# A change to a kernel

A Trainium2 kernel in raw Bass for eight cores. Each change is traced through the code before it is run; then its result is given, and at the end why.

## The inputs

From the reference program:

~~~python
kernel_name = 'mk_prb_d1_jaxref_1024_5dbbf7'
~~~

The reference program's inputs, by name, type and shape, before any split over the cores:

~~~text
L0_attn_x: float32 [32, 2048, 1024]
L0_attn_w_in: float32 [3072, 1024]
L0_attn_w_out: float32 [1024, 1024]
L0_ffn_weight_q: int8 [1024, 1024]
L0_ffn_weight_scale: float32 [1024]
L0_ffn_bias: float32 [1024]
~~~

## The kernel

This version passes the check below. Parts that the changes do not touch are left out, as marked.

~~~python
import numpy as np
import ml_dtypes
import concourse.bass as bass
import concourse.mybir as mybir
from concourse.bass_utils import run_bass_kernel_spmd
from contextlib import ExitStack
F32 = mybir.dt.float32
BF16 = mybir.dt.bfloat16
I8 = mybir.dt.int8
U32 = mybir.dt.uint32
ALU = mybir.AluOpType
AF = mybir.ActivationFunctionType
AX = mybir.AxisListType.X
BF = ml_dtypes.bfloat16
H = 16
E = 1024
TOK = 512
NCORES = 8
SEQ = 2048
SLOPES = [2.0 ** (-(h + 1) * 8.0 / H) for h in range(H)]
MAGIC = 12582912.0
SCALE = 0.125
NE = 7
CENTER = 32.0
NPB = 5
PAIR2 = 3
NXR = 3
ENGS = ("sync", "tensor", "vector", "scalar", "gpsimd")
SEM_OF = {"tensor": "T", "vector": "V", "scalar": "S", "gpsimd": "G"}
TILES = [4, 0, 1, 2, 3]
STEPS = 5
SLOTS = 8
PV_BEAT = {0: 4, 1: 4, 2: 5, 3: 5, 4: 6}
PV_BEAT_ODD = {0: 4, 1: 4, 2: 5, 3: 5, 4: 5}
PER_BLOCK = STEPS * SLOTS
PLAN = [
# ... lines 37 to 46 left out
    [("V", 0, 1), ("V", 0, 2), ("V", 0, 3), None, None],
    [("K", 2, 0), ("Q", 2, 0), ("V", 1, 0), None, None],
    [("K", 3, 0), ("Q", 3, 0), ("V", 1, 1), None, None],
    [("K", 4, 0), ("Q", 4, 0), ("V", 1, 2), None, None],
    [("V", 1, 3), ("K", 5, 0), ("Q", 5, 0), None, None],
    [("K", 6, 0), ("Q", 6, 0), None, None, None],
    [("K", 7, 0), ("Q", 7, 0), None, None, None],
    PLAN[7],
]
XN_LOAD = {(0, 0): 0, (1, 0): 1, (2, 0): 2, (3, 0): 3}
XN_STAT = {(1, 1): 0, (2, 1): 1, (3, 1): 2, (4, 1): 3}
XN_NORM = {(1, 2): 0, (2, 2): 1, (3, 2): 2, (4, 2): 3}
XN_AMAX = {(1, 4): 0, (2, 4): 1, (3, 4): 2, (4, 4): 3}
XN_TURN_DMA = (5, 4)
XN_SCALES = (5, 0)
XR_LOAD_OWN = {(5, 0): 0, (7, 0): 1, (7, 3): 2}
XQ_MAKE_OWN = {(7, 1): 0}
XQ_TURN_OWN = {(7, 3): 0}
XR_LOAD = {(3, 3): 3}
XQ_MAKE = {(0, 2): 1, (1, 3): 2, (4, 2): 3}
XB_MAKE = {(0, 1): 0, (2, 3): 1, (4, 3): 2, (5, 2): 3}
XQ_TURN = {(0, 4): 1, (3, 2): 2, (4, 4): 3}
FROWS_AT = (2, 0)
LAST_SLOT = [("FO", 0, 0), ("FO", 0, 1), ("FO", 1, 0), ("FO", 1, 1), ("FO", 2, 0)]
END_PLAN = {(0, 0): ("F", 2, 1), (0, 2): ("F", 3, 0), (0, 3): ("F", 3, 1), (0, 4): ("P", 0, 0),
            (1, 0): ("P", 0, 1), (1, 1): ("P", 1, 0), (1, 2): ("P", 1, 1), (1, 3): ("P", 2, 0),
            (1, 4): ("P", 2, 1), (2, 0): ("P", 3, 0), (2, 1): ("P", 3, 1)}
LAST_LOAD = {(0, 1): 0, (0, 2): 1, (5, 0): 2, (6, 3): 3}
LAST_MAKE = {(4, 4): 0, (5, 3): 1, (6, 4): 2, (7, 2): 3}
LAST_TURN = {(5, 2): 0, (6, 3): 1, (7, 2): 2, (7, 4): 3}
LAST_BIAS = {(5, 2): 0, (6, 1): 1, (7, 1): 2}
END_BIAS = (0, 0)
FIRST_NORM = {(1, 0): 0, (1, 1): 1, (1, 2): 2, (1, 3): 3}
FIRST_TURN = {(1, 4): 0, (2, 0): 1, (2, 1): 2, (2, 2): 3}
FIRST_WEIGHTS = {(2, 4): (8, 9, 10, 11, 12, 13, 14, 15)}
FIRST_MEAN = {(2, 0): 0, (2, 1): 1, (2, 2): 2, (2, 3): 3}
FIRST_AMAX = {(0, 1): 0, (0, 2): 1, (0, 3): 2, (0, 4): 3}
FIRST_SCALES = (1, 0)
SECOND_LOAD = {(0, 3): 0, (0, 4): 1, (2, 3): 2, (3, 0): 3}
SECOND_STAT = {(1, 4): 0, (2, 1): 1, (3, 3): 2, (4, 1): 3}
SECOND_NORM = {(2, 0): 0, (2, 2): 1, (3, 4): 2, (4, 2): 3}
SECOND_AMAX = {(2, 2): 0, (2, 4): 1, (4, 0): 2, (4, 4): 3}
def _split3(x):
    out = []
    rest = np.asarray(x, np.float64)
    for _ in range(3):
        part = rest.astype(np.float32).astype(BF)
        out.append(part)
        rest = rest - part.astype(np.float64)
    return out
def _host_constants():
    c = {}
    c["ident"] = np.eye(128, dtype=BF)
    jj = np.arange(128)[None, :]
    pp = np.arange(128)[:, None]
    tri = np.zeros((128, 256), BF)
    tri[:, 0:128] = np.where(jj > pp, 0.0, 1.0).astype(BF)
    tri[:, 128:256] = np.where(jj < pp, 0.0, 1.0).astype(BF)
    c["tri"] = tri
    pos = np.arange(512, dtype=np.float64)
    er = np.zeros((2, NE, 2, PAIR2, 512), BF)
    for h in range(2 * PAIR2):
        s8 = 8.0 * SLOPES[h]
        keys = _split3(-s8 * (pos + CENTER + 256.0))
        for slot in range(2):
            sign = 1.0 if slot == 0 else -1.0
            off = _split3(np.full(512, sign * s8 * 256.0))
            rows = [np.full(512, s8).astype(BF)] + keys + off
            for r in range(NE):
                er[h % 2, r, slot, h // 2] = rows[r]
    c["erows"] = er.reshape(2, NE, 2 * PAIR2 * 512)
    kb = np.zeros((128, H - 2 * PAIR2, 8), np.float32)
# ... lines 119 to 125 left out
    for v, (qrow, sign) in enumerate([(np.zeros(512, BF), 1.0), (q, -1.0), (q, 1.0)]):
        rows = [qrow] + [one] * 3 + [(one * BF(sign)).astype(BF)] * 3
        for r in range(NE):
            fr[v, r, :] = rows[r][None, :]
    c["frows"] = fr.reshape(3, NE, 1024)
    return c
class Prog:
    def __init__(self, sem_names):
        self.ops = {e: [] for e in ENGS}
        self.cnt = {s: 0 for s in sem_names}
    def op(self, eng, fn, waits=(), inc=True):
        sem = SEM_OF[eng] if inc else None
        self.ops[eng].append((fn, list(waits), sem, 1))
        if sem is None:
            return None
        self.cnt[sem] += 1
        return (sem, self.cnt[sem])
    def dma(self, eng, dst, src, sem, waits=()):
        self.ops[eng].append((lambda e, d=dst, s=src: e.dma_start(out=d, in_=s), list(waits), sem, 16))
        self.cnt[sem] += 16
        return (sem, self.cnt[sem])
    def turn(self, dst, src, sem, waits=()):
        self.ops["sync"].append((lambda e, d=dst, s=src: e.dma_start_transpose(d, s), list(waits), sem, 16))
        self.cnt[sem] += 16
        return (sem, self.cnt[sem])
    def emit(self, block, sems):
        for eng_name in ENGS:
            ops_list = self.ops[eng_name]
            deco = {"sync": block.sync, "tensor": block.tensor, "vector": block.vector,
                    "scalar": block.scalar, "gpsimd": block.gpsimd}[eng_name]
            def body(eng, ops_list=ops_list):
                seen = {}
                for fn, waits, sem, amt in ops_list:
                    for (s, v) in waits:
                        if v > seen.get(s, 0):
                            eng.wait_ge(sems[s], v)
                            seen[s] = v
                    inst = fn(eng)
                    if sem is not None:
                        inst.then_inc(sems[sem], amt)
            deco(body)
def build_nc(n_seq=4, n_blk=4):
    nc = bass.Bass("TRN2", target_bir_lowering=False)
    NT = n_seq * n_blk
    def dram(name, shape, dt, kind="ExternalInput"):
        return nc.dram_tensor(name, shape, dt, kind=kind).ap()
    xh = dram("x", [NT * TOK, E], F32)
    outh = dram("out", [NT * TOK, E], F32, "ExternalOutput")
    w2h = dram("w2", [16, 128, 1024], F32)
    wvh = dram("wv", [2, 128, 4096], F32)
# ... lines 176 to 185 left out
    with ExitStack() as ctx:
        def sb(name, shape, dt):
            return ctx.enter_context(nc.sbuf_tensor(name, shape, dt))
        wv_sb = sb("wv_sb", [128, 2 * 8 * 512], BF16)
        wout_sb = sb("wout_sb", [128, 8 * 1024], BF16)
        wq_sb = sb("wq_sb", [128, 8 * 1024], BF16)
# ... lines 192 to 195 left out
        tri_sb = sb("tri_sb", [128, 256], BF16)
        xpre = [sb(f"xpre{i}", [128, 1024], F32) for i in range(2)]
        xn = [sb(f"xn{i}", [128, 1024], BF16) for i in range(4)]
        xres = [sb(f"xres{i}", [128, 1024], F32) for i in range(3)]
        xqt = sb("xqt", [128, 512], F32)
        xq = sb("xq", [128, 1024], BF16)
        xqfm = [sb(f"xqfm{i}", [128, 1024], BF16) for i in range(2)]
        xnfm = [sb(f"xnfm{i}", [128, 8 * 512], BF16) for i in range(2)]
        qa = sb("qa", [128, 4 * 512], BF16)
        qb = sb("qb", [128, 4 * 512], BF16)
# ... lines 206 to 212 left out
        ofm = [sb(f"ofm{i}", [128, 8 * 512], BF16) for i in range(2)]
        rbuf = sb("r", [128, 512], F32)
        ubuf = [sb(f"u{i}", [128, 512], F32) for i in range(4)]
        small = sb("small", [128, 126], F32)
        small_at = 0
        def cut(n, w):
            nonlocal small_at
            o = small_at
            small_at += n * w
            return [small[:, o + i * w:o + (i + 1) * w] for i in range(n)]
        stbn = cut(4, 12)
        mv = cut(4, 2)
        veps = cut(4, 1)
        negm = cut(3, 4)
        rstd = cut(3, 4)
        amx = cut(2, 4)
        xs = cut(3, 4)
        rxs = cut(1, 4)[0]
        alpha = cut(3, 4)
        mhalf = cut(1, 1)[0]
        nmr = cut(1, 4)[0]
        def ps(name, cols):
            return ctx.enter_context(nc.psum_tensor(name, [128, cols], F32))
        sc = [ps(f"sc{i}", 1024) for i in range(2)]
        oa = ps("oa", 512)
        ob = ps("ob", 512)
        dn = [ps(f"dn{i}", 512) for i in range(2)]
        dma_sems = (["TN", "TQ0", "TQ1", "C", "CK", "CI", "CW", "CB", "XS2", "XS3", "WV0", "WV1", "WO", "WQ", "EA", "EB", "FA", "FB"]
                    + [f"W{i}" for i in range(4)] + [f"WB{i}" for i in range(16)] + [f"WG{i}" for i in range(4)] + [f"WS{i}" for i in range(4)]
                    + [f"XP{i}" for i in range(2)] + [f"XR{i}" for i in range(NXR)]
                    + [f"ST{i}" for i in range(8)])
        sem_names = ["T", "V", "S", "G"] + dma_sems
        sems = {s: ctx.enter_context(nc.semaphore(s)) for s in sem_names}
        P = Prog(sem_names)
        def kslot(h, slot, c0, w):
            t = ka if h % 2 == 0 else kb
            o = (slot * PAIR2 + h // 2) * 512 + c0
            return t[:, o:o + w]
        def k2slot(p, slot):
            o = (slot * (8 - PAIR2) + p - PAIR2) * 512
            return k2[:, o:o + 512]
        def q2tile(p):
            return q2[:, 512 * (p % 2):512 * (p % 2) + 512]
        def qtile(h, buf, c0, w):
            t = qa if h % 2 == 0 else qb
            return t[:, buf * 512 + c0:buf * 512 + c0 + w]
        def vlhs(h, slot, tc):
            o = ((slot * 4 + tc) * 8 + h // 2) * 192
            return vst[:, o:o + 128] if h % 2 == 0 else vst[:, o + 64:o + 192]
        def vdst(slot, tc, half):
            o = ((slot * 4 + tc) * 8 + half * 4) * 192
            v = vst[:, o:o + 768].rearrange("p (a h d) -> p a h d", a=4, h=3)
            return v[:, :, 0:3:2, :]
        def rows_of(t, tc):
            r = t * TOK + tc * 128
            return slice(r, r + 128)
        dn_free = [[], []]
        dn_next = 0
        sc_free = [[], []]
        o_free = []
        p_free = [[] for _ in range(NPB)]
        r_free = []
        u_free = [[] for _ in range(8)]
        wqk_free = [[] for _ in range(4)]
        wb_free = [[], []]
        wqk_ready = {}
        w2bf_done = {}
        k_done = {}
        q_done = {}
        v_done = {}
        k_seen = {}
        q_seen = {}
        v_seen = {}
        f_ready = {}
        ofm_done = {}
        ofm_free = [[], []]
        xnfm_ready = {}
        xnfm_free = [[], []]
        xpre_ready = {}
        xpre_free = [[], []]
        xn_ready = {}
        xn_free = [[] for _ in range(4)]
        xres_ready = {}
        xres_free = [[] for _ in range(NXR)]
        xb_ready = {}
        xq_ready = {}
        xq_free = []
        xqt_free = []
        xqfm_ready = {}
        xqfm_free = [[], []]
        stats = {}
        u_ready = {}
        sc_done = {}
# ... lines 306 to 310 left out
        after = []
        last_adds = []
        def xsrc(t, tc):
            return xpre[tc % 2] if t > 0 or tc < 2 else xres[tc - 2]
        ci_tok = P.dma("sync", ident_sb[:, :], identh, "CI")
        for tc in range(4):
            xpre_ready[(0, tc)] = P.dma("sync", xsrc(0, tc)[:, :], xh[rows_of(0, tc), :],
                                        f"XP{tc}" if tc < 2 else f"XS{tc}")
        z = []
        for t_, r0, r1 in [(ka, 64, 128), (kb, 0, 64)]:
            z.append(P.op("scalar", lambda e, a=t_, r0=r0, r1=r1: e.memzero(a[r0:r1, :])))
        for t_, r0, r1 in [(qa, 64, 128), (qb, 0, 64)]:
            z.append(P.op("scalar", lambda e, a=t_, r0=r0, r1=r1: e.memzero(a[r0:r1, :])))
        e_tok = [P.dma("sync", ka[64:64 + NE, :], erowh[0], "EA", waits=[z[0]]),
                 P.dma("sync", kb[0:NE, :], erowh[1], "EB", waits=[z[1]])]
        def load_frows(buf, variant, waits):
            a = P.dma("sync", qa[64:64 + NE, buf * 512:buf * 512 + 1024], frowh[variant], "FA", waits=waits)
            b = P.dma("sync", qb[0:NE, buf * 512:buf * 512 + 1024], frowh[variant], "FB")
            return [a, b]
        f_odd = load_frows(2, 2, [z[2], z[3]])
        f_even = load_frows(0, 0, f_odd)
        for buf in range(2):
            f_ready[buf] = f_even
            f_ready[2 + buf] = f_odd
        c_tok = P.dma("sync", tri_sb[:, :], trih, "C")
        kb_tok = P.dma("sync", kbias_sb[:, :], kbiash, "CK")
        late_c = {}
        def load_late_constants():
            late_c["wsb"] = P.dma("sync", wsb_sb[:, :], wsbh, "CW")
            late_c["biasb"] = P.dma("sync", biasb_sb[:, :], biasbh, "CB")
        QK = [(k, p) for p in range(8) for k in ("K", "Q")]
        def fc_of(seq):
            kind, p = QK[seq % 16]
            return 8 + p if kind == "K" else p
        def wtile(seq):
            if seq < 16:
                t_ = wq_sb if seq < 8 else wout_sb
                return t_[:, 1024 * (seq % 8):1024 * (seq % 8) + 1024]
            return wqk[seq % 4][:, :]
        def load_first(seq, waits=()):
            wqk_ready[seq] = P.dma("gpsimd", wtile(seq), w2h[fc_of(seq)], f"WB{seq}", waits=waits)
        def load_wqk(seq):
            if not 16 <= seq < 16 * NT:
                return
            i = seq % 4
            if seq < 32:
                waits = wqk_free[i] + ([w2bf_done[seq - 4]] if seq >= 20 else [])
                wqk_ready[seq] = P.dma("gpsimd", wqk[i][:, :], w2h[fc_of(seq)], f"WG{i}", waits=waits)
            else:
                waits = list(wqk_free[i])
                if seq < 48:
                    waits += [w2bf_done[seq - 16], w2bf_done[28 + i]]
                wqk_ready[seq] = P.dma("sync", wqk[i][:, :], w2bf[fc_of(seq)], f"W{i}", waits=waits)
        def store_wqk(seq):
            if 16 <= seq < 32:
                w2bf_done[seq] = P.dma("sync", w2bf[fc_of(seq)], wqk[seq % 4][:, :], f"WS{seq % 4}",
                                       waits=[wqk_ready[seq]])
# ... lines 368 to 373 left out
        def load_wv0():
            wv_tok.append(P.dma("gpsimd", wv_sb[:, 0:4096], wvh[0], "WV0"))
        def set_ones():
            vones = vst[:, :].rearrange("p (a c) -> p a c", c=192)[:, :, 64:128]
            ones_tok.append(P.op("gpsimd", lambda e: e.memset(vones, 1.0)))
        def load_wv1():
            wv_tok.append(P.dma("gpsimd", wv_sb[:, 4096:8192], wvh[1], "WV1"))
        def load_wq():
            late_w["wq"] = P.dma("gpsimd", wq_sb[:, :], wqh, "WQ", waits=wb_free[0])
        def load_wout():
            late_w["wout"] = P.dma("gpsimd", wout_sb[:, :], wouth, "WO", waits=wb_free[1] + xnfm_ready[1])
        def xn_load(t, tc):
            if (t, tc) not in xpre_ready:
                i = tc % 2
                xpre_ready[(t, tc)] = P.dma("sync", xpre[i][:, :], xh[rows_of(t, tc), :], f"XP{i}",
                                            waits=xpre_free[i])
        def xn_stat(t, tc):
            i, g = tc % 4, t % 3
            x = xsrc(t, tc)
            P.op("vector", lambda e: e.bn_stats(out=stbn[i][:, 0:6], in_=x[:, 0:512]),
                 waits=[xpre_ready[(t, tc)]], inc=False)
            v = P.op("vector", lambda e: e.bn_stats(out=stbn[i][:, 6:12], in_=x[:, 512:1024]))
            v = P.op("vector", lambda e: e.bn_aggr(out=mv[i][:, :], in_=stbn[i][:, :]), waits=[v])
            n = P.op("gpsimd", lambda e: e.tensor_scalar(
                out=negm[g][:, tc:tc + 1], in0=mv[i][:, 0:1], scalar1=-1.0, scalar2=0.0,
                op0=ALU.mult, op1=ALU.add), waits=[v])
            d = P.op("gpsimd", lambda e: e.tensor_scalar(
                out=x[:, :], in0=x[:, :], scalar1=negm[g][:, tc:tc + 1], scalar2=1.0,
                op0=ALU.add, op1=ALU.mult), waits=[n])
            stats[("d", t, tc)] = d
            ve = P.op("gpsimd", lambda e: e.tensor_scalar(
                out=veps[i][:, :], in0=mv[i][:, 1:2], scalar1=1e-5, scalar2=1.0,
                op0=ALU.add, op1=ALU.mult))
            stats[("rstd", t, tc)] = P.op("gpsimd", lambda e: e.tensor_tensor(
                out=rstd[g][:, tc:tc + 1], in0=veps[i][:, :], in1=mhalf[:, :], op=ALU.pow),
                waits=[ve, g_half])
        def xn_first(tc):
            x = xsrc(0, tc)
            P.op("vector", lambda e: e.bn_stats(out=stbn[tc][:, 0:6], in_=x[:, 0:512]),
                 waits=[xpre_ready[(0, tc)]], inc=False)
            v = P.op("vector", lambda e: e.bn_stats(out=stbn[tc][:, 6:12], in_=x[:, 512:1024]))
            v = P.op("vector", lambda e: e.bn_aggr(out=mv[tc][:, :], in_=stbn[tc][:, :]), waits=[v])
            ve = P.op("gpsimd", lambda e: e.tensor_scalar(
                out=veps[tc][:, :], in0=mv[tc][:, 1:2], scalar1=1e-5, scalar2=1.0,
                op0=ALU.add, op1=ALU.mult), waits=[v])
            n = P.op("gpsimd", lambda e: e.tensor_scalar(
                out=negm[0][:, tc:tc + 1], in0=mv[tc][:, 0:1], scalar1=-1.0, scalar2=0.0,
                op0=ALU.mult, op1=ALU.add))
            r = P.op("gpsimd", lambda e: e.tensor_tensor(
                out=rstd[0][:, tc:tc + 1], in0=veps[tc][:, :], in1=mhalf[:, :], op=ALU.pow),
                waits=[ve, g_half])
            m = P.op("gpsimd", lambda e: e.tensor_tensor(
                out=nmr[:, tc:tc + 1], in0=negm[0][:, tc:tc + 1], in1=rstd[0][:, tc:tc + 1], op=ALU.mult),
                waits=[n, r])
            stats[("n", tc)] = n
            stats[("rstd", 0, tc)] = r
            xn_ready[(0, tc)] = P.op("scalar", lambda e: e.activation(
                out=xn[tc][:, :], in_=x[:, :], func=AF.Identity, bias=nmr[:, tc:tc + 1],
                scale=rstd[0][:, tc:tc + 1]), waits=[m])
        def xn_less_mean(tc):
            x = xsrc(0, tc)
            stats[("d", 0, tc)] = P.op("gpsimd", lambda e: e.tensor_scalar(
                out=x[:, :], in0=x[:, :], scalar1=negm[0][:, tc:tc + 1], scalar2=1.0,
                op0=ALU.add, op1=ALU.mult), waits=[stats[("n", tc)], xn_ready[(0, tc)]])
        def xn_norm(t, tc):
            i, g = tc % 4, t % 3
            x = xsrc(t, tc)
            tok = P.op("gpsimd", lambda e: e.tensor_scalar(
                out=xn[tc][:, :], in0=x[:, :], scalar1=rstd[g][:, tc:tc + 1], scalar2=1.0,
                op0=ALU.mult, op1=ALU.mult),
                waits=[stats[("rstd", t, tc)], stats[("d", t, tc)]] + xn_free[tc])
            xn_ready[(t, tc)] = tok
        def xn_amax(t, tc):
            i, g = tc % 4, t % 3
            x = xsrc(t, tc)
            tok = P.op("vector", lambda e: e.tensor_reduce(
                out=amx[t % 2][:, tc:tc + 1], in_=x[:, :], axis=AX, op=ALU.max,
                apply_absolute_value=True), waits=[stats[("d", t, tc)]])
            if t == 0 and tc >= 2:
                xres_free[tc - 2][:] = [tok, xn_ready[(t, tc)]]
            else:
                xpre_free[tc % 2][:] = [tok, xn_ready[(t, tc)]]
            stats[("amx", t, tc)] = tok
        def xn_scales(t):
            g = t % 3
            v = P.op("vector", lambda e: e.tensor_tensor(
                out=rxs[:, :], in0=amx[t % 2][:, :], in1=rstd[g][:, :], op=ALU.mult),
                waits=[stats[("rstd", t, 3)], stats[("amx", t, 3)]])
            v = P.op("vector", lambda e: e.tensor_scalar(
                out=xs[g][:, :], in0=rxs[:, :], scalar1=1e-6, scalar2=1.0 / 127.0,
                op0=ALU.max, op1=ALU.mult), waits=[v])
            v = P.op("vector", lambda e: e.reciprocal(out=rxs[:, :], in_=xs[g][:, :]), waits=[v])
            v = P.op("vector", lambda e: e.tensor_tensor(
                out=alpha[g][:, :], in0=rxs[:, :], in1=rstd[g][:, :], op=ALU.mult), waits=[v])
            stats[("alpha", t)] = v
        def turn(src, ready):
            nonlocal dn_next
            b = dn_next % 2
            dn_next += 1
            bank = dn[b][:, :].bitcast(BF16)
            tok = None
            for ec in range(8):
                tok = P.op("tensor", lambda e, ec=ec: e.transpose(
                    bank[:, 128 * ec:128 * (ec + 1)], src[:, 128 * ec:128 * (ec + 1)], ident_sb[:, :]),
                    waits=(ready + [ci_tok] + dn_free[b]) if ec == 0 else (), inc=(ec == 7))
            return b, bank, tok
        def xn_turn_dma(t):
            for tc in range(4):
                dst = xnfm[t % 2][:, :].rearrange("p (a b) -> p a b", b=512)[:, :, 128 * tc:128 * (tc + 1)]
                tok = P.turn(dst, xn[tc][:, :], "TN", [xn_ready[(t, tc)]] + xnfm_free[t % 2])
            for tc in range(4):
                xn_free[tc] = [tok]
            xnfm_ready[t] = [tok]
        def xn_turn(t, tc):
            b, bank, tok = turn(xn[tc], [xn_ready[(t, tc)]])
            xn_free[tc] = [tok]
            def evac():
                dst = xnfm[t % 2][:, :].rearrange("p (a b) -> p a b", b=512)[:, :, 128 * tc:128 * (tc + 1)]
                src = bank.rearrange("p (a b) -> p a b", a=8)
                if tc == 3:
                    s = P.op("scalar", lambda e: e.copy(out=dst, in_=src), waits=[tok])
                else:
                    s = P.op("vector", lambda e: e.tensor_copy(out=dst, in_=src), waits=[tok])
                dn_free[b] = [s]
                xnfm_ready.setdefault(t, []).append(s)
            after.append(evac)
        def xres_of(t, tc):
            if t == NT - 1 and tc < 2:
                return xpre[tc], xpre_free[tc], f"XP{tc}"
            i = (4 * t + (tc - 2 if t == NT - 1 else tc)) % NXR
            return xres[i], xres_free[i], f"XR{i}"
        def xr_load(t, tc):
            buf, free, sem = xres_of(t, tc)
            xres_ready[(t, tc)] = P.dma("sync", buf[:, :], xh[rows_of(t, tc), :], sem, waits=free)
        def xq_make(t, tc):
            buf, g = xres_of(t, tc)[0], t % 3
            for hf in range(2):
                cols = slice(512 * hf, 512 * hf + 512)
                a = P.op("gpsimd", lambda e, cols=cols: e.tensor_scalar(
                    out=xqt[:, :], in0=buf[:, cols], scalar1=negm[g][:, tc:tc + 1],
                    scalar2=alpha[g][:, tc:tc + 1], op0=ALU.add, op1=ALU.mult),
                    waits=[xres_ready[(t, tc)], stats[("alpha", t)]] + xqt_free)
                v = P.op("gpsimd", lambda e: e.tensor_scalar(
                    out=xqt[:, :], in0=xqt[:, :], scalar1=1.0, scalar2=MAGIC,
                    op0=ALU.mult, op1=ALU.add), waits=[a])
                v = P.op("gpsimd", lambda e, cols=cols: e.tensor_scalar(
                    out=xq[:, cols], in0=xqt[:, :], scalar1=1.0, scalar2=-MAGIC,
                    op0=ALU.mult, op1=ALU.add), waits=[v] + xq_free)
                xqt_free[:] = [v]
            xq_ready[(t, tc)] = v
            stats[("taken", t, tc)] = a
        def xq_bias(t, tc):
            buf = xres_of(t, tc)[0]
            for q in range(4):
                cols = slice(256 * q, 256 * q + 256)
                xb_ready[(t, tc)] = P.op("gpsimd", lambda e, cols=cols: e.tensor_tensor(
                    out=buf[:, cols], in0=buf[:, cols], in1=biasb_sb[:, cols], op=ALU.add),
                    waits=[late_c["biasb"], stats[("taken", t, tc)]])
        def xq_turn(t, tc):
            dst = xqfm[tc % 2][:, :].rearrange("p (a b) -> p a b", a=8)
            tok = P.turn(dst, xq[:, :], f"TQ{tc % 2}", [xq_ready[(t, tc)]] + xqfm_free[tc % 2])
            xq_free[:] = [tok]
            xqfm_ready[(t, tc)] = tok
        def group(n, lhs, rhs, waits):
            nonlocal dn_next
            b = dn_next % 2
            dn_next += 1
            tok = None
            for k in range(n):
                tok = P.op("tensor", lambda e, k=k: e.matmul(
                    out=dn[b][:, :], lhsT=lhs(k), rhs=rhs(k), start=(k == 0), stop=(k == n - 1)),
                    waits=(waits + dn_free[b]) if k == 0 else (), inc=(k == n - 1))
            return b, tok
        def group_kq(kind, t, p):
            seq = 16 * t + QK.index((kind, p))
            w = wtile(seq)
            b, tok = group(8, lambda k: w[:, 128 * k:128 * (k + 1)],
                           lambda k: xnfm[t % 2][:, 512 * k:512 * (k + 1)],
                           [wqk_ready[seq]] + xnfm_ready[t])
            if seq >= 16:
                wqk_free[seq % 4] = [tok]
            else:
                wb_free[seq // 8] = [tok]
            xnfm_free[t % 2] = [tok]
            store_wqk(seq + 2)
            if seq + 4 >= 32:
                load_wqk(seq + 4)
            def evac():
                if 20 <= seq + 4 < 32:
                    load_wqk(seq + 4)
                if p >= PAIR2:
                    if kind == "K":
                        dst, old = k2slot(p, t % 2), k_seen.get((t % 2, p), [])
                    else:
                        dst, old = q2tile(p), q_seen.get(("q2", p % 2), [])
                    v = P.op("vector", lambda e: e.tensor_copy(out=dst, in_=dn[b][:, :]), waits=[tok] + old)
                    dn_free[b] = [v]
                    (k_done if kind == "K" else q_done)[(t, p)] = [v]
                    return
                if kind == "K":
                    o = ((t % 2) * PAIR2 + p) * 512
                    da, db = ka[0:64, o:o + 512], kb[64:128, o:o + 512]
                    old = k_seen.get((t % 2, p), [])
                else:
                    buf = 2 * (t % 2) + p % 2
                    da, db = qa[0:64, buf * 512:buf * 512 + 512], qb[64:128, buf * 512:buf * 512 + 512]
                    old = q_seen.get(buf, [])
                s = P.op("scalar", lambda e: e.copy(out=da, in_=dn[b][0:64, :]), waits=[tok] + old)
                v = P.op("vector", lambda e: e.tensor_copy(out=db, in_=dn[b][64:128, :]), waits=[tok] + old)
                dn_free[b] = [s, v]
                (k_done if kind == "K" else q_done)[(t, p)] = [s, v]
            after.append(evac)
        def group_v(t, half, tc):
            b, tok = group(8, lambda k: xnfm[t % 2][:, 512 * k + 128 * tc:512 * k + 128 * (tc + 1)],
                           lambda k: wv_sb[:, 4096 * half + 512 * k:4096 * half + 512 * (k + 1)],
                           [wv_tok[half]] + xnfm_ready[t])
            xnfm_free[t % 2] = [tok]
            def evac():
                old = v_seen.get((t % 2, half), [])
                s2 = P.op("scalar", lambda e: e.copy(
                    out=vdst(t % 2, tc, half), in_=dn[b][:, :].rearrange("p (a h d) -> p a h d", a=4, h=2)),
                    waits=[tok] + old)
                dn_free[b] = [s2]
                v_done[(t, half)] = s2
            after.append(evac)
        def u_of(t, tc, half):
            i = 2 * tc + half
            if t == NT - 1 and tc >= 2:
                return i, xn[i - 4][:, :].bitcast(F32)
            return i % 4, ubuf[i % 4][:, :]
        def group_f(t, tc, half):
            b, tok = group(8, lambda k: xqfm[tc % 2][:, 128 * k:128 * (k + 1)],
                           lambda k: wq_sb[:, 1024 * k + 512 * half:1024 * k + 512 * (half + 1)],
                           [xqfm_ready[(t, tc)], late_w["wq"]])
            xqfm_free[tc % 2] = [tok]
            ui, u = u_of(t, tc, half)
            g = t % 3
            cols = slice(512 * half, 512 * half + 512)
            def evac():
                v = P.op("vector", lambda e: e.scalar_tensor_tensor(
                    out=u[:, :], in0=dn[b][:, :], scalar=xs[g][:, tc:tc + 1],
                    in1=wsb_sb[:, cols], op0=ALU.mult, op1=ALU.mult),
                    waits=(xn_free[ui - 4] if ui >= 4 else []) + [tok, late_c["wsb"]] + u_free[ui])
                dn_free[b] = [v]
                u_ready[(t, tc, half)] = v
                if t == NT - 1:
                    last_adds.append((t, tc, half))
            after.append(evac)
        def add_rows(t, tc, half, ready):
            _, u = u_of(t, tc, half)
            buf, free, _ = xres_of(t, tc)
            for q in range(2):
                a = P.op("gpsimd", lambda e, q=q: e.tensor_tensor(
                    out=u[:, 256 * q:256 * q + 256], in0=u[:, 256 * q:256 * q + 256],
                    in1=buf[:, 512 * half + 256 * q:512 * half + 256 * q + 256], op=ALU.add),
                    waits=[ready, xb_ready[(t, tc)]])
            free[:] = [a]
            return a
        def group_p(t, tc, half):
            of = ofm[t % 2]
            b, tok = group(8, lambda k: of[:, 512 * k + 128 * tc:512 * k + 128 * (tc + 1)],
                           lambda k: wout_sb[:, 1024 * k + 512 * half:1024 * k + 512 * (half + 1)],
                           [ofm_done[(t, 7)], late_w["wout"]])
            ofm_free[t % 2] = [tok]
            ui, u = u_of(t, tc, half)
            cols = slice(512 * half, 512 * half + 512)
            def evac():
                v = P.op("vector", lambda e: e.tensor_tensor(
                    out=u[:, :], in0=dn[b][:, :], in1=u[:, :], op=ALU.add),
                    waits=[tok, u_ready[(t, tc, half)]])
                dn_free[b] = [v]
                a = v if t == NT - 1 else add_rows(t, tc, half, v)
                st = P.dma("sync", outh[rows_of(t, tc), 512 * half:512 * half + 512], u[:, :],
                           f"ST{ui}", waits=[a])
                u_free[ui] = [st]
            after.append(evac)
        def dense(t, item):
# ... lines 651 to 653 left out
            if kind in ("K", "Q", "V"):
                if 0 <= t < NT:
                    group_v(t, a, c) if kind == "V" else group_kq(kind, t, a)
            elif kind in ("K+", "Q+", "V+"):
                if t + 1 < NT:
                    group_v(t + 1, a, c) if kind == "V+" else group_kq(kind[0], t + 1, a)
            elif kind == "FO":
# ... lines 661 to 663 left out
        def parts(t, j):
            first = t % n_blk == 0
            if j == 4:
                return [(4, 0, 512)]
            if j == 3:
                return [] if first else [(3, 0, 512)]
            cut = 128 * (j + 1)
            return ([] if first else [(j, 0, cut)]) + [(j + 5, cut, 512)]
        def key_of(t, c):
            return (t % 2, c - 4) if c >= 4 else ((t - 1) % 2, c)
        def scores(b, t, p, j):
            todo = parts(t, j)
            if not todo:
                return
            buf = 2 * (t % 2) + p % 2
            waits = (sc_free[b % 2] + k_done[(t, p)] + q_done[(t, p)] + f_ready[buf] + e_tok)
            tok = None
            for hp in range(2):
                h = 2 * p + hp
                for (c, c0, c1) in todo:
                    slot, tc = key_of(t, c)
                    last = hp == 1 and c == todo[-1][0]
                    tok = P.op("tensor", lambda e, h=h, slot=slot, tc=tc, c0=c0, c1=c1, hp=hp: e.matmul(
                        out=sc[b % 2][:, 512 * hp + c0:512 * hp + c1],
                        lhsT=kslot(h, slot, 128 * tc, 128), rhs=qtile(h, buf, c0, c1 - c0),
                        start=True, stop=True), waits=waits, inc=last)
                    waits = ()
            sc_done[b] = tok
            q_seen[buf] = [tok]
            for slot in range(2):
                k_seen[(slot, p)] = [tok]
        def scores2(b, t, p, j):
# ... lines 696 to 702 left out
            for (c, c0, c1) in todo:
                slot, tc = key_of(t, c)
                for hp in range(2):
                    r = slice(64 * hp, 64 * hp + 64)
                    tok = P.op("tensor", lambda e, r=r, slot=slot, tc=tc, c0=c0, c1=c1, hp=hp: e.matmul(
                        out=sc[b % 2][:, 512 * hp + c0:512 * hp + c1],
# ... lines 709 to 731 left out
        def exps(b, t, j):
            todo = parts(t, j)
            if not todo:
                return
            c0 = todo[0][1]
            pt = pbuf[b % NPB][:, :].rearrange("p (h c) -> p h c", h=2)[:, :, c0:512]
            st = sc[b % 2][:, :].rearrange("p (h c) -> p h c", h=2)[:, :, c0:512]
            exp_done[b] = P.op("scalar", lambda e: e.activation(out=pt, in_=st, func=AF.Exp, scale=SCALE),
                               waits=[sc_done[b]] + p_free[b % NPB])
            sc_free[b % 2] = [exp_done[b]]
# ... lines 742 to 781 left out
        def den(t, p, tok):
            r = rbuf
            P.op("scalar", lambda e: e.activation(out=r[0:64, :], in_=oa[64:128, :], func=AF.Ln),
                 waits=[tok] + r_free, inc=False)
            s = P.op("scalar", lambda e: e.activation(out=r[64:128, :], in_=ob[0:64, :], func=AF.Ln))
            return P.op("scalar", lambda e: e.activation(out=r[:, :], in_=r[:, :], func=AF.Exp, scale=-1.0),
                        waits=[s])
        def norm(t, p, tok):
            r = rbuf
            dst = ofm[t % 2]
            old = ofm_free[t % 2] if p == 0 else []
            P.op("vector", lambda e: e.tensor_tensor(
                out=dst[0:64, 512 * p:512 * (p + 1)], in0=oa[0:64, :], in1=r[0:64, :], op=ALU.mult),
                waits=[tok] + old, inc=False)
            v = P.op("vector", lambda e: e.tensor_tensor(
                out=dst[64:128, 512 * p:512 * (p + 1)], in0=ob[64:128, :], in1=r[64:128, :], op=ALU.mult))
            o_free[:] = [v]
            r_free[:] = [v]
            ofm_done[(t, p)] = v
        last_mask = None
        for t in range(-1, NT + 1):
            for slot in range(SLOTS):
                for i in range(STEPS):
                    b = PER_BLOCK * (t + 1) + STEPS * slot + i
                    at = (slot, i)
                    own = 0 <= t < NT
                    j = TILES[i]
                    halves = own and slot >= PAIR2
# ... lines 810 to 828 left out
                    if own:
# ... lines 830 to 835 left out
                        if j in n_tiles:
                            beat = b - i + (PV_BEAT_ODD if halves and slot % 2 else PV_BEAT)[i]
                            pv_plan.setdefault(beat, []).append((b, t, slot, j, j == n_tiles[-1]))
                    if t == NT:
                        if at in END_PLAN:
                            dense(t, END_PLAN[at])
                    else:
                        dense(t, LAST_SLOT[i] if t == NT - 1 and slot == 7 else (PLAN_0 if t == 0 else PLAN)[slot][i])
                    if 0 < t + 1 < NT and at == XN_TURN_DMA:
                        xn_turn_dma(t + 1)
                    if t + 1 == 0 and at in FIRST_TURN:
                        xn_turn(0, FIRST_TURN[at])
                    load_at, make_at, turn_at = (
                        (LAST_LOAD, LAST_MAKE, LAST_TURN) if t == NT - 1
                        else (XR_LOAD_OWN, XQ_MAKE_OWN, XQ_TURN_OWN))
                    if own and at in turn_at:
                        xq_turn(t, turn_at[at])
                    if 0 <= t - 1 < NT - 1 and at in XQ_TURN:
                        xq_turn(t - 1, XQ_TURN[at])
                    for (bp, tp, pp, jp, lastp) in pv_plan.pop(b, []):
# ... lines 856 to 859 left out
                    if t + 1 == 0:
# ... lines 861 to 875 left out
                        if at in FIRST_MEAN:
                            xn_less_mean(FIRST_MEAN[at])
                    elif t + 1 < NT:
                        load, stat, norm_at, amax, scales_at = (
                            (SECOND_LOAD, SECOND_STAT, SECOND_NORM, SECOND_AMAX, XN_SCALES) if t == 0
# ... lines 881 to 884 left out
                            xn_scales(0)
                        if at in load:
                            xn_load(t + 1, load[at])
                        if at in stat:
                            xn_stat(t + 1, stat[at])
                        if at in norm_at:
                            xn_norm(t + 1, norm_at[at])
                        if at in amax:
                            xn_amax(t + 1, amax[at])
                        if at == scales_at:
                            xn_scales(t + 1)
                    if own and at in load_at:
                        xr_load(t, load_at[at])
                    if own and at in make_at:
                        xq_make(t, make_at[at])
                    if 0 <= t - 1 < NT - 1:
                        if at in XR_LOAD:
                            xr_load(t - 1, XR_LOAD[at])
                        if at in XQ_MAKE:
                            xq_make(t - 1, XQ_MAKE[at])
                        if at in XB_MAKE:
                            xq_bias(t - 1, XB_MAKE[at])
                    for item in [k for k in last_adds if (k[0], k[1]) in xb_ready]:
                        last_adds.remove(item)
                        u_ready[item] = add_rows(*item, u_ready[item])
                    if t == NT - 1 and at in LAST_BIAS:
                        xq_bias(t, LAST_BIAS[at])
                    if t == NT and at == END_BIAS:
                        xq_bias(t - 1, 3)
                    if t == 0 and at == (1, 0):
                        for seq in range(16, 20):
                            load_wqk(seq)
                    if t == 0 and at == (2, 0):
                        load_late_constants()
                    if t == 0 and at == (3, 1):
                        load_wq()
                    if t == 0 and at == (7, 2):
                        load_wout()
                    if own and at == FROWS_AT and t % 2 == 1 and t + 1 < NT:
                        fr = load_frows(0, 0 if (t + 1) % n_blk == 0 else 1, q_seen[0] + q_seen[1])
                        f_ready[0] = f_ready[1] = fr
        for f in after:
            f()
        P.ops["sync"].append((lambda e: e.nop(), [(s, P.cnt[s]) for s in dma_sems if P.cnt[s]], None, 1))
        block = ctx.enter_context(nc.Block())
        P.emit(block, sems)
    return nc
def _shard_inputs(L0_attn_x, L0_attn_w_in, L0_attn_w_out, L0_ffn_weight_q,
                  L0_ffn_weight_scale, L0_ffn_bias, n_seq=4, n_cores=NCORES):
    x = np.ascontiguousarray(np.asarray(L0_attn_x, np.float32))
    w_in = np.asarray(L0_attn_w_in, np.float32)
    w_out = np.asarray(L0_attn_w_out, np.float32)
    wq = np.asarray(L0_ffn_weight_q, np.int8)
    ws = np.asarray(L0_ffn_weight_scale, np.float32)
    bi = np.asarray(L0_ffn_bias, np.float32)
    w_inT = np.ascontiguousarray(w_in.T)
# ... lines 941 to 956 left out
def kernel(L0_attn_x, L0_attn_w_in, L0_attn_w_out, L0_ffn_weight_q,
           L0_ffn_weight_scale, L0_ffn_bias):
    in_maps = _shard_inputs(L0_attn_x, L0_attn_w_in, L0_attn_w_out,
                            L0_ffn_weight_q, L0_ffn_weight_scale, L0_ffn_bias)
    nc = build_nc(n_seq=4, n_blk=4)
    res = run_bass_kernel_spmd(nc, in_maps, core_ids=list(range(NCORES)))
    out = np.concatenate([r["out"].reshape(4, SEQ, E) for r in res.results], axis=0)
    return np.ascontiguousarray(out.astype(np.float32))
~~~

## The check

Each version is built for the chip and then run in the instruction-level simulator with its race detector on. The run must end, and the outputs must be finite and agree with the reference within bounds. A version can fail by a data race, a semaphore race, a deadlock, NaN or inf, wrong values, a read of memory that it has not written, or a refusal by the build. The simulator fills memory that was never written with NaN and refuses most reads of bytes that still belong to an earlier tile. The race detector takes semaphore waits and drains, with what follows from them, as order. Queue order serves between TensorE's matmuls and transposes, except in the row-tile case below; on another engine it does not order a compute instruction's write after an earlier compute instruction's read, whatever the distance. It also counts as data races, when nothing orders them, two engines on one PSUM bank and 32-partition quadrant, reads included; two matmuls from different row tiles of one tiling mode into one bank and quadrant; and two Pool instructions in which different Q7 cores both read or both write the same 16 partitions, the cores being counted from each operand's start partition. A wait on an engine's compute instruction covers its earlier compute instructions. Most reads of SBUF or PSUM bytes last written under another tensor's name are refused, padding included.

## Change 1, to the kernel above

~~~diff
--- before.py
+++ after.py
@@ -71,11 +71,10 @@
 END_PLAN = {(0, 0): ("F", 2, 1), (0, 2): ("F", 3, 0), (0, 3): ("F", 3, 1), (0, 4): ("P", 0, 0),
             (1, 0): ("P", 0, 1), (1, 1): ("P", 1, 0), (1, 2): ("P", 1, 1), (1, 3): ("P", 2, 0),
             (1, 4): ("P", 2, 1), (2, 0): ("P", 3, 0), (2, 1): ("P", 3, 1)}
-LAST_LOAD = {(0, 1): 0, (0, 2): 1, (5, 0): 2, (6, 3): 3}
-LAST_MAKE = {(4, 4): 0, (5, 3): 1, (6, 4): 2, (7, 2): 3}
-LAST_TURN = {(5, 2): 0, (6, 3): 1, (7, 2): 2, (7, 4): 3}
-LAST_BIAS = {(5, 2): 0, (6, 1): 1, (7, 1): 2}
-END_BIAS = (0, 0)
+LAST_LOAD = {(0, 1): 0, (0, 2): 1, (1, 3): 2, (1, 4): 3}
+LAST_MAKE = {(3, 4): 0, (4, 4): 1, (5, 4): 2, (6, 3): 3}
+LAST_TURN = {(4, 2): 0, (5, 2): 1, (6, 2): 2, (7, 1): 3}
+LAST_BIAS = {(4, 3): 0, (5, 2): 1, (6, 1): 2, (7, 1): 3}
 FIRST_NORM = {(1, 0): 0, (1, 1): 1, (1, 2): 2, (1, 3): 3}
 FIRST_TURN = {(1, 4): 0, (2, 0): 1, (2, 1): 2, (2, 2): 3}
 FIRST_WEIGHTS = {(2, 4): (8, 9, 10, 11, 12, 13, 14, 15)}
@@ -237,7 +236,7 @@
         oa = ps("oa", 512)
         ob = ps("ob", 512)
         dn = [ps(f"dn{i}", 512) for i in range(2)]
-        dma_sems = (["TN", "TQ0", "TQ1", "C", "CK", "CI", "CW", "CB", "XS2", "XS3", "WV0", "WV1", "WO", "WQ", "EA", "EB", "FA", "FB"]
+        dma_sems = (["TN", "TQ0", "TQ1", "TL0", "TL1", "TL2", "TL3", "C", "CK", "CI", "CW", "CB", "XS2", "XS3", "WV0", "WV1", "WO", "WQ", "EA", "EB", "FA", "FB"]
                     + [f"W{i}" for i in range(4)] + [f"WB{i}" for i in range(16)] + [f"WG{i}" for i in range(4)] + [f"WS{i}" for i in range(4)]
                     + [f"XP{i}" for i in range(2)] + [f"XR{i}" for i in range(NXR)]
                     + [f"ST{i}" for i in range(8)])
@@ -275,6 +274,7 @@
         u_free = [[] for _ in range(8)]
         wqk_free = [[] for _ in range(4)]
         wb_free = [[], []]
+        wv_free = [[], []]
         wqk_ready = {}
         w2bf_done = {}
         k_done = {}
@@ -498,14 +498,38 @@
                 xnfm_ready.setdefault(t, []).append(s)
             after.append(evac)
         def xres_of(t, tc):
-            if t == NT - 1 and tc < 2:
-                return xpre[tc], xpre_free[tc], f"XP{tc}"
-            i = (4 * t + (tc - 2 if t == NT - 1 else tc)) % NXR
+            if t == NT - 1:
+                if tc < 2:
+                    return xpre[tc], xpre_free[tc], f"XP{tc}"
+                return wv_sb[:, 2048 * (tc - 2):2048 * (tc - 1)].bitcast(F32), wv_free[0], f"XS{tc}"
+            i = (4 * t + tc) % NXR
             return xres[i], xres_free[i], f"XR{i}"
         def xr_load(t, tc):
             buf, free, sem = xres_of(t, tc)
             xres_ready[(t, tc)] = P.dma("sync", buf[:, :], xh[rows_of(t, tc), :], sem, waits=free)
+        def xqfm_of(t, tc):
+            if t == NT - 1:
+                return wv_sb[:, 4096 + 1024 * tc:5120 + 1024 * tc], wv_free[1]
+            return xqfm[tc % 2][:, :], xqfm_free[tc % 2]
+        def xq_make_last(tc):
+            t = NT - 1
+            buf, g = xres_of(t, tc)[0], t % 3
+            for hf in range(2):
+                cols = slice(512 * hf, 512 * hf + 512)
+                tmp = xn[hf][:, :].bitcast(F32)
+                a = P.op("vector", lambda e, cols=cols, tmp=tmp: e.tensor_scalar(
+                    out=tmp, in0=buf[:, cols], scalar1=negm[g][:, tc:tc + 1],
+                    scalar2=alpha[g][:, tc:tc + 1], op0=ALU.add, op1=ALU.mult),
+                    waits=[xres_ready[(t, tc)], stats[("alpha", t)]] + xn_free[hf] + xnfm_free[NT % 2])
+                v = P.op("vector", lambda e, hf=hf, tmp=tmp: e.tensor_scalar(
+                    out=xnfm[NT % 2][:, 1024 * tc + 512 * hf:1024 * tc + 512 * hf + 512], in0=tmp,
+                    scalar1=MAGIC, scalar2=MAGIC, op0=ALU.add, op1=ALU.subtract), waits=[a])
+            xq_ready[(t, tc)] = v
+            stats[("taken", t, tc)] = a
         def xq_make(t, tc):
+            if t == NT - 1:
+                xq_make_last(tc)
+                return
             buf, g = xres_of(t, tc)[0], t % 3
             for hf in range(2):
                 cols = slice(512 * hf, 512 * hf + 512)
@@ -530,9 +554,13 @@
                     out=buf[:, cols], in0=buf[:, cols], in1=biasb_sb[:, cols], op=ALU.add),
                     waits=[late_c["biasb"], stats[("taken", t, tc)]])
         def xq_turn(t, tc):
-            dst = xqfm[tc % 2][:, :].rearrange("p (a b) -> p a b", a=8)
-            tok = P.turn(dst, xq[:, :], f"TQ{tc % 2}", [xq_ready[(t, tc)]] + xqfm_free[tc % 2])
-            xq_free[:] = [tok]
+            dst, free = xqfm_of(t, tc)
+            dst = dst.rearrange("p (a b) -> p a b", a=8)
+            src = xnfm[NT % 2][:, 1024 * tc:1024 * tc + 1024] if t == NT - 1 else xq[:, :]
+            tok = P.turn(dst, src, f"TL{tc}" if t == NT - 1 else f"TQ{tc % 2}",
+                         [xq_ready[(t, tc)]] + free)
+            if t < NT - 1:
+                xq_free[:] = [tok]
             xqfm_ready[(t, tc)] = tok
         def group(n, lhs, rhs, waits):
             nonlocal dn_next
@@ -588,6 +616,7 @@
                            lambda k: wv_sb[:, 4096 * half + 512 * k:4096 * half + 512 * (k + 1)],
                            [wv_tok[half]] + xnfm_ready[t])
             xnfm_free[t % 2] = [tok]
+            wv_free[half][:] = [tok]
             def evac():
                 old = v_seen.get((t % 2, half), [])
                 s2 = P.op("scalar", lambda e: e.copy(
@@ -602,10 +631,12 @@
                 return i, xn[i - 4][:, :].bitcast(F32)
             return i % 4, ubuf[i % 4][:, :]
         def group_f(t, tc, half):
-            b, tok = group(8, lambda k: xqfm[tc % 2][:, 128 * k:128 * (k + 1)],
+            rows, free = xqfm_of(t, tc)
+            b, tok = group(8, lambda k: rows[:, 128 * k:128 * (k + 1)],
                            lambda k: wq_sb[:, 1024 * k + 512 * half:1024 * k + 512 * (half + 1)],
                            [xqfm_ready[(t, tc)], late_w["wq"]])
-            xqfm_free[tc % 2] = [tok]
+            if t < NT - 1:
+                free[:] = [tok]
             ui, u = u_of(t, tc, half)
             g = t % 3
             cols = slice(512 * half, 512 * half + 512)
@@ -909,8 +940,6 @@
                         u_ready[item] = add_rows(*item, u_ready[item])
                     if t == NT - 1 and at in LAST_BIAS:
                         xq_bias(t, LAST_BIAS[at])
-                    if t == NT and at == END_BIAS:
-                        xq_bias(t - 1, 3)
                     if t == 0 and at == (1, 0):
                         for seq in range(16, 20):
                             load_wqk(seq)
~~~

### Trace

**Step 1. Hunks.**
- LAST_* tables: block 15 loads, makes, transposes and biases move earlier; END_BIAS goes.
- dma_sems gains TL0..TL3, making 67 names (4 engine + 63 DMA).
- wv_free is added, one list per half.
- xres_of: block 15 rows 2 and 3 live in wv_sb columns 0:2048 and 2048:4096 as F32, on XS2/XS3.
- xqfm_of: block 15 transposes land in wv_sb columns 4096+1024*tc.
- xq_make_last: runs on vector, temporaries xn[0]/xn[1], output xnfm[0].
- xq_turn: sources xnfm[0] for block 15, increments TL{tc}.
- group_v records wv_free; group_f reads through xqfm_of.
- The END_BIAS call is removed.

NT = 16, so the last block is t = 15, and NT % 2 = 0 while t % 2 = 1.

**Step 2. Bounds and shapes.** wv_sb has 8192 columns. tc = 3 gives 7168:8192 for the transpose and 2048:4096 for the residual. 2048 bf16 columns are 1024 F32 columns, which matches the row load with no cast, so the sync queue may carry it. tmp is xn[hf] viewed as [128,512] F32, the view u_of already takes. Output columns 1024*3+512+512 = 4096 fit xnfm. The transpose source and destination are 2-byte data in SBUF. No new SBUF tensor is allocated. 67 semaphores stay below the 256 on the core, of which some are reserved.

**Step 3. Is wv_sb half 0 free when rows 2 and 3 are loaded?** The loads are at (1,3) and (1,4) of t = 15 with `waits=free`, that is wv_free[0], the T token of the last V half 0 group emitted. Would a V half 0 group come later? PLAN's general rows are left out. Printed lines bound it: pair 0's PV for i = 3 (j = 2, whose new tile is c = 7, token chunk 3) is planned at slot start + 5 = (1,0), so chunk 3 of half 0 has to be issued by then. PLAN_0 has it in row 0. V+ items at t = 15 fail `t + 1 < NT`. The T token covers earlier matmuls, and those waited on wv_tok, so the original weight load is ordered too.

**Step 4. Is half 1 free at the first transpose?** xq_turn(15,0) is at (4,2) and waits on wv_free[1]. Half 1 serves pairs 4..7. Pair 4's PV of chunk 3 is at (5,0), which alone would permit a V group as late as (4,4). PLAN_0 puts ("V",1,3) at (4,0). The general table is not printed. PLAN_0 takes three items per row in rows 0 to 4 and two in rows 5 and 6, leaving 2*5 + 3*2 = 16 places, exactly the 8 F and 8 P items. Dense items are emitted before the turn. No printed line puts a V half 1 group of block 15 after it; this remains the least visible point.

**Step 5. The temporaries on vector.** The first op writes xn[0], the second reads it with `waits=[a]`. For the next tc, the write of xn[0] lists only xres_ready, alpha, xn_free and xnfm_free, no token of the earlier reader. Does queue order have to serve? For tc = 0 the order is a0, v0, a1, v1. v1 waits for a1's V count, and a wait on a1 covers v0. So v0 is complete before anything issued after v1, including a0 of tc = 1. For xn[1]: v0 of tc = 1 waits for a0 of tc = 1, which covers v1 of tc = 0, ahead of a1 of tc = 1. Two buffers with these waits order every reuse, through tc = 3.

**Step 6. First use of xn[0]/xn[1].** xn_turn_dma(15) at t = 14 (5,4) sets xn_free[0..3] to the last TN token. The full count covers all four transposes, and each waited on its xn_ready, so the gpsimd writes are ordered before vector's.

**Step 7. xn reused as u.** u_of(15,2,0) is xn[0], first written by the evacuation of FO 2 0 at (7,4); the last make is at (6,3). v0 of tc = 3 is covered by v1's wait. xn[1] is written by the evacuation of F 2 1 at t = 16. Its group waits dn_free[b], a V token of an FO evacuation issued after the tc = 3 make, and the evacuation waits its T token. That covers v1 of tc = 3.

**Step 8. xnfm[0].** At t = 15 the groups read xnfm[1]. xnfm_free[0] holds the last T token of block 14's groups, and make waits on it. xn_turn_dma(16) is excluded. The four tc regions are disjoint, and each transpose waits for v of hf = 1, covering v of hf = 0. Nothing overwrites the sources afterwards.

**Step 9. Scalar operands.** negm[0] is written by gpsimd. alpha's chain waits stats rstd(15,3), a G token after every negm write of block 15. Vector therefore has negm ordered, and it waits on alpha's V token itself. Both scalars are F32 [128,1].

**Step 10. Rounding.** (x + MAGIC) − MAGIC now sits in one instruction. The Trainium skill's VectorE page gives FP32 internal compute with fp32 ALU slices, so the add rounds before the subtract. The results are integers up to about 127, exact in bf16.

**Step 11. Semaphores.** XS2 and XS3 go 16 → 32. The old wait for 16 stands in vector's queue before block 0's statistics; the new DMA waits a T token that descends from them. TL0..TL3 have one DMA each. Transposes all issue from sync, one stream, so the skill's DMA-page warning about two transposing streams is not met.

**Step 12. Bias and adds.** Bias for tc = 0..3 at (4,3), (5,2), (6,1), (7,1) follows makes at (3,4), (4,4), (5,4), (6,3). It waits `stats[("taken", ...)]`, now the V token of a at hf = 1, which covers hf = 0's read and, transitively, the row load. Writing buf in place is thus after both reads. (15,3) is biased before its F groups, so last_adds finds xb_ready. Removing END_BIAS takes away only this call.

**Step 13. Turns and consumers.** Turns at (4,2), (5,2), (6,2), (7,1) follow their makes. FO 0 0 is at (7,0), FO 2 0 at (7,4), F 3 0 at (0,2) of t = 16; every xqfm_ready key exists. In group_f, `free[:] = [tok]` for t < 15 updates the same xqfm_free list. add_rows overwrites wv_free[0] only after both loads. Every wait names a token already created, so no cycle can form. dense is partly left out, but its F/FO calls keep their signatures.

**Step 14. Weighing.** No fault was found in the printed lines. The riskiest access is the transpose into wv_sb half 1 at (4,2), closed by `wv_free[half][:] = [tok]` provided the last V 1 group is emitted before it. Next is the reuse of xn[0]/xn[1], closed by `waits=[a]` in the second op. The forecast is a pass.

Verdict before the run: it passes the check (chance of passing: 86 in 100).

### Result

The version passed the check. It also gave the right result on a Trainium2 chip.

## Why change 1 passed

A near version failed with a semaphore race:

~~~text
SemaphoreRace: PE (I-11638) waits for semaphore $105 TQ0 >= 480, which can be met by SP (I-1178) (incremented it to 480) and also by SP (I-1187) (incremented it to 496): on hardware the wait may pass after either.
~~~

From that version to this one:

~~~diff
--- before.py
+++ after.py
@@ -237,5 +237,5 @@
         ob = ps("ob", 512)
         dn = [ps(f"dn{i}", 512) for i in range(2)]
-        dma_sems = (["TN", "TQ0", "TQ1", "C", "CK", "CI", "CW", "CB", "XS2", "XS3", "WV0", "WV1", "WO", "WQ", "EA", "EB", "FA", "FB"]
+        dma_sems = (["TN", "TQ0", "TQ1", "TL0", "TL1", "TL2", "TL3", "C", "CK", "CI", "CW", "CB", "XS2", "XS3", "WV0", "WV1", "WO", "WQ", "EA", "EB", "FA", "FB"]
                     + [f"W{i}" for i in range(4)] + [f"WB{i}" for i in range(16)] + [f"WG{i}" for i in range(4)] + [f"WS{i}" for i in range(4)]
                     + [f"XP{i}" for i in range(2)] + [f"XR{i}" for i in range(NXR)]
@@ -558,5 +558,6 @@
             dst = dst.rearrange("p (a b) -> p a b", a=8)
             src = xnfm[NT % 2][:, 1024 * tc:1024 * tc + 1024] if t == NT - 1 else xq[:, :]
-            tok = P.turn(dst, src, f"TQ{tc % 2}", [xq_ready[(t, tc)]] + free)
+            tok = P.turn(dst, src, f"TL{tc}" if t == NT - 1 else f"TQ{tc % 2}",
+                         [xq_ready[(t, tc)]] + free)
             if t < NT - 1:
                 xq_free[:] = [tok]
@@ -635,5 +636,6 @@
                            lambda k: wq_sb[:, 1024 * k + 512 * half:1024 * k + 512 * (half + 1)],
                            [xqfm_ready[(t, tc)], late_w["wq"]])
-            free[:] = [tok]
+            if t < NT - 1:
+                free[:] = [tok]
             ui, u = u_of(t, tc, half)
             g = t % 3
~~~

The fragile place is the completion count of the last block's row transposes. Before it, blocks 0 to 14 put two transposes each on TQ0, so row 2 of block 14 brings it to 30 × 16 = 480. The PE wait for 480 is likely the F group's `xqfm_ready[(t, tc)]` for that row.

In the near version row 0 of block 15 used the same name through `f"TQ{tc % 2}"` and raised TQ0 to 496. Its destination is in `wv_sb`, so it waited on `wv_free[1]` and its source, not on `xqfm_free[0]`. Nothing it waited on followed the PE wait for 480 or the increment to 480. The message names that pair: SP I-1178 to 480 and SP I-1187 to 496; the mapping to rows is likely.

For blocks below 15 the reuse is safe because each transpose waits on `xqfm_free[tc % 2]`, a T token of a group that already passed the previous TQ wait. The change keeps that list and gives block 15 `f"TL{tc}"`, one DMA per semaphore.

The deciding rule comes from the message, and the Trainium skill's DMA page agrees: two DMAs in flight on one semaphore can fill each other's count. So the near fault could feed stale rows to the matmul on a chip (not run). The change passed both the simulator and the chip.

The trace in hindsight. Step 11 decides it: "TL0..TL3 have one DMA each" is exactly what keeps the count clean. It did not follow TQ0 from 480 to a possible 496, nor say that moving the destination to `wv_sb` drops the `xqfm_free` wait, so the closest risk was closed by a fact rather than examined. Step 14 ranked the overwrite of `wv_sb` half 1 first.

Step 4 rested on left-out PLAN rows and a count of 16 blank places, a guess; steps 3 and 13 leaned partly on unseen lines too. The pass shows no race or wrong value there, but does not confirm the guess itself.

To carry over. When a DMA's destination moves to another buffer, check whether the old buffer's free list was also what ordered its semaphore's next increment after the earlier wait; if so, it needs its own semaphore, that order restored, an order after the increments which that wait counts, or a wait that takes the full count of both.
